# Both layernorm normalisations moved from ScalarE to VectorE, with the bias buffers and their semaphores removed

A Trainium2 kernel in raw Bass, reviewed for correctness before it was run.

## The reference

~~~python
import numpy as np
import jax
import jax.numpy as jnp
def _softmax(x, axis=-1):
    return jax.nn.softmax(x, axis=axis)
def _gelu(x):
    return jax.nn.gelu(x, approximate=True)
def _silu(x):
    return jax.nn.silu(x)
def _sigmoid(x):
    return jax.nn.sigmoid(x)
def _layernorm(x, axis=-1, eps=1e-05):
    m = jnp.mean(x, axis=axis, keepdims=True)
    v = jnp.var(x, axis=axis, keepdims=True)
    return (x - m) / jnp.sqrt(v + eps)
def _scatter_add(tgt, idx, src, axis=0):
    return tgt.at[idx].add(src)
def _segment_sum(src, seg, n):
    return jax.ops.segment_sum(src, seg, n)
kernel_name = 'mk_flamingo_gated_d1_seqx_r8_a9c8e6'
def setup_inputs(seed: int=0):
    np.random.seed(seed)
    _w = jnp.asarray
    def _rec_inputs():
        import jax
        import jax.numpy as jnp
        _rk = jax.random.key(seed)
        x = -0.0003929 + 0.9999 * jax.random.normal(jax.random.fold_in(_rk, 1), (16, 128, 256), jnp.float32)
        _lenS = 128 - jax.random.randint(jax.random.fold_in(_rk, 7), (16,), 0, max(1, 128 // 4) + 1, jnp.int32)
        _lenS2 = 128 - jax.random.randint(jax.random.fold_in(_rk, 8), (16,), 0, max(1, 128 // 4) + 1, jnp.int32)
        _ctx_2048P = jax.random.normal(jax.random.fold_in(_rk, 11), (16, 16, 256), jnp.float32)
        _ctx_2048c = jax.random.dirichlet(jax.random.fold_in(_rk, 511), 0.3 * jnp.ones((16,), jnp.float32), (16, 128))
        _ctx_2048t = jnp.einsum('bsk,bkd->bsd', _ctx_2048c, _ctx_2048P)
        _ctx_2048t = _ctx_2048t * jax.lax.rsqrt(jnp.mean(jnp.square(_ctx_2048t)) + 1e-12) * 0.953939
        ctx_2048 = -0.000514642 + 1.00011 * (_ctx_2048t + 0.3 * jax.random.normal(jax.random.fold_in(_rk, 611), (16, 128, 256), jnp.float32))
        _g = jax.random.normal(jax.random.fold_in(_rk, 9001), (2, 1), jnp.float32)
        _g = jnp.sign(_g) * jnp.maximum(jnp.abs(_g), 1.0) + (_g == 0) * 1.0
        g_xattn = _g[0]
        g_ffn = _g[1]
        return (x, ctx_2048, g_xattn, g_ffn)
    x, ctx_2048, g_xattn, g_ffn = _rec_inputs()
    def _L0_xattn_setup():
        import jax, jax.numpy as jnp
        import numpy as np
        DIM = 256
        NHEADS = 32
        HEAD_DIM = DIM // NHEADS
        EPS = 1e-06
        def _rmsnorm(t):
            return t * jax.lax.rsqrt(jnp.mean(t * t, axis=-1, keepdims=True) + EPS)
        key = jax.random.key(seed)
        kx, kc, kq, kk, kv = jax.random.split(key, 5)
        x = jax.random.normal(kx, (2, 512, DIM), dtype=jnp.float32)
        context = jax.random.normal(kc, (2, 64, DIM), dtype=jnp.float32)
        std = 0.02
        Wq = jax.random.normal(kq, (DIM, DIM), dtype=jnp.float32) * std
        Wk = jax.random.normal(kk, (DIM, DIM), dtype=jnp.float32) * std
        Wv = jax.random.normal(kv, (DIM, DIM), dtype=jnp.float32) * std
        return {'x': x, 'context': context, 'Wq': Wq, 'Wk': Wk, 'Wv': Wv}
    _L0_xattn_all = _L0_xattn_setup()
    _L0_xattn_in = {k: v for k, v in _L0_xattn_all.items() if k in ('Wq', 'Wk', 'Wv')}
    del _L0_xattn_all
    def _L0_ffn_setup():
        import jax, jax.numpy as jnp
        import numpy as np
        DIM = 256
        HID = 704
        ZERO_POINT = 128.0
        def _qlinear(x, wq, scale):
            W = (wq.astype(jnp.float32) - ZERO_POINT) * scale[:, None]
            return jnp.einsum('bsd,hd->bsh', x, W)
        key = jax.random.key(seed)
        ks = jax.random.split(key, 7)
        B, S = (4, 256)
        sg = jax.random.uniform(ks[1], (HID,)) * (0.02 / np.sqrt(DIM)) + 0.0001
        su = jax.random.uniform(ks[3], (HID,)) * (0.02 / np.sqrt(DIM)) + 0.0001
        sd = jax.random.uniform(ks[5], (DIM,)) * (0.02 / np.sqrt(HID)) + 0.0001
        return {'x': jax.random.normal(ks[0], (B, S, DIM), dtype=jnp.float32), 'wq_gate': jax.random.randint(ks[2], (HID, DIM), 0, 32, dtype=jnp.int32), 's_gate': sg, 'wq_up': jax.random.randint(ks[4], (HID, DIM), 0, 32, dtype=jnp.int32), 's_up': su, 'wq_down': jax.random.randint(ks[6], (DIM, HID), 0, 32, dtype=jnp.int32), 's_down': sd}
    _L0_ffn_all = _L0_ffn_setup()
    _L0_ffn_in = {k: v for k, v in _L0_ffn_all.items() if k in ('wq_gate', 's_gate', 'wq_up', 's_up', 'wq_down', 's_down')}
    del _L0_ffn_all
    return {'x': x, 'ctx_2048': ctx_2048, 'g_xattn': g_xattn, 'g_ffn': g_ffn, 'L0_xattn_Wq': _L0_xattn_in['Wq'], 'L0_xattn_Wk': _L0_xattn_in['Wk'], 'L0_xattn_Wv': _L0_xattn_in['Wv'], 'L0_ffn_wq_gate': _L0_ffn_in['wq_gate'], 'L0_ffn_s_gate': _L0_ffn_in['s_gate'], 'L0_ffn_wq_up': _L0_ffn_in['wq_up'], 'L0_ffn_s_up': _L0_ffn_in['s_up'], 'L0_ffn_wq_down': _L0_ffn_in['wq_down'], 'L0_ffn_s_down': _L0_ffn_in['s_down']}
def reference(x, ctx_2048, g_xattn, g_ffn, L0_xattn_Wq, L0_xattn_Wk, L0_xattn_Wv, L0_ffn_wq_gate, L0_ffn_s_gate, L0_ffn_wq_up, L0_ffn_s_up, L0_ffn_wq_down, L0_ffn_s_down):
    import jax
    import jax.numpy as jnp
    def _L0_xattn_ref(x, context, Wq, Wk, Wv):
        import jax, jax.numpy as jnp
        import numpy as np
        DIM = 256
        NHEADS = 32
        HEAD_DIM = DIM // NHEADS
        EPS = 1e-06
        def _rmsnorm(t):
            return t * jax.lax.rsqrt(jnp.mean(t * t, axis=-1, keepdims=True) + EPS)
        b, n, _ = x.shape
        m = context.shape[1]
        q = x @ Wq.T
        k_raw = context @ Wk.T
        v_raw = context @ Wv.T
        q = q.reshape(b, n, NHEADS, HEAD_DIM).transpose(0, 2, 1, 3)
        kv = jnp.concatenate([k_raw, v_raw], axis=-1)
        kv = kv.reshape(b, m, NHEADS, HEAD_DIM, 2)
        k = kv[..., 0].transpose(0, 2, 1, 3)
        v = kv[..., 1].transpose(0, 2, 1, 3)
        q = _rmsnorm(q)
        k = _rmsnorm(k)
        scale = HEAD_DIM ** (-0.5)
        scores = jnp.einsum('bhnd,bhmd->bhnm', q, k) * scale
        attn = jax.nn.softmax(scores, axis=-1)
        out = jnp.einsum('bhnm,bhmd->bhnd', attn, v)
        return out.transpose(0, 2, 1, 3).reshape(b, n, NHEADS * HEAD_DIM)
    def _L0_ffn_ref(x, wq_gate, s_gate, wq_up, s_up, wq_down, s_down):
        import jax, jax.numpy as jnp
        import numpy as np
        DIM = 256
        HID = 704
        ZERO_POINT = 128.0
        def _qlinear(x, wq, scale):
            W = (wq.astype(jnp.float32) - ZERO_POINT) * scale[:, None]
            return jnp.einsum('bsd,hd->bsh', x, W)
        gate = _qlinear(x, wq_gate, s_gate)
        gate = jax.nn.silu(gate)
        up = _qlinear(x, wq_up, s_up)
        return _qlinear(gate * up, wq_down, s_down)
    x = x + jnp.tanh(g_xattn[0]) * _L0_xattn_ref(_layernorm(x, axis=-1), ctx_2048, L0_xattn_Wq, L0_xattn_Wk, L0_xattn_Wv)
    x = x + jnp.tanh(g_ffn[0]) * _L0_ffn_ref(_layernorm(x, axis=-1), L0_ffn_wq_gate, L0_ffn_s_gate, L0_ffn_wq_up, L0_ffn_s_up, L0_ffn_wq_down, L0_ffn_s_down)
    return x
_drawn_inputs = setup_inputs
def setup_inputs(seed=0):
    import zlib
    import numpy as np
    out = dict(_drawn_inputs(seed))
    spreads = {}
    factors = {'L0_ffn_s_gate': 8.0, 'L0_ffn_s_up': 8.0, 'L0_ffn_s_down': 8.0}
    for name, (base, spread) in spreads.items():
        noise = np.random.default_rng([zlib.crc32(name.encode()), seed]).standard_normal(out[name].shape)
        drawn = base * np.exp(spread * noise) if base else spread * noise
        out[name] = jnp.asarray(drawn.astype(out[name].dtype))
    for name, factor in factors.items():
        out[name] = (out[name] * factor).astype(out[name].dtype)
    return out
~~~

## The kernel before

This version passed the check below.

Parts that the change does not touch are left out, as marked.

~~~python
from contextlib import ExitStack
import concourse.bass as bass
from concourse import mybir
ALU = mybir.AluOpType
ACT = mybir.ActivationFunctionType
AX = mybir.AxisListType
F32 = mybir.dt.float32
F32R = mybir.dt.float32r
F16 = mybir.dt.float16
I32 = mybir.dt.int32
P = 128
HD = 8
LN_EPS = 1e-5
RMS_EPS = 1e-6
ZERO_POINT = 128.0
MID_SCALE = 0.375 ** 0.2
NEWTON_EXCESS = 0.001
START_SCALE = (0.5 * MID_SCALE / (1 - NEWTON_EXCESS)) ** (1 / 3)
START_BITS = 1593900416.0
ROOT_STEPS = 7
UNIT = 64.0
F32R_INTEGERS = 4096.0
BLOCK = 32
SLOTW = HD + 1
HEADS_PER_OCTET = 8
def build_program(nc, x, ctx, g_xattn, g_ffn, Wq, Wk, Wv, wq_gate, s_gate, wq_up, s_up, wq_down, s_down, out):
    B, S, D = x.shape
    HID = wq_gate.shape[0]
    H = D // HD
    KC = D // P
    NJ = -(-HID // P)
    LAST = HID - (NJ - 1) * P
    PAIRS = B // 2
    OCTETS = H // HEADS_PER_OCTET
    GROUPS = H // 4
    TOK = 2 * S
# ... lines 37 to 43 left out
    TASKS = ["turn0", "out0", "v0", "stackq0", "stackk0", "qk0", "ffn2", "ffn3", "ffn4", "ffn5", "turn1",
             "out1", "v1", "stackq1", "stackk1", "qk1", "turn2", "y0", "y1", "ffn0", "ffn1"]
    PREP = {"ffn2": 0, "ffn3": 1, "ffn4": 2, "ffn5": 3, "turn2": 4, "y0": 5, "y1": 6, "ffn0": 7, "ffn1": 8}
    NBANK = 3
# ... lines 48 to 57 left out
    FIRST, FIRST_STEADY, LAST_STEADY = -1, 2, PAIRS - 3
    def use(p, task):
        pos = TASKS.index(task)
        q = p if isinstance(p, int) else FIRST_STEADY
        n = sum(exists(i, t) for i in range(FIRST, q + 1) for k, t in enumerate(TASKS)
                if k % NBANK == pos % NBANK and (i < q or k <= pos))
        return pos % NBANK, n if isinstance(p, int) else n + len(TASKS) // NBANK * (p - FIRST_STEADY)
    BATCHES = ((0, 1), (1, 4), (4, B))
    def since(v, least):
        return v >= least if isinstance(v, int) else True
    with ExitStack() as stack:
        def sb(name, shape, dt=F32):
            return stack.enter_context(nc.sbuf_tensor(name, shape, dt))
        def sem(name):
            return stack.enter_context(nc.semaphore(name))
# ... lines 73 to 89 left out
        wide = sb("wide", [1, 1], I32)
        scales = sb("scales", [P, 3, NJ])
        half_gate = sb("half_gate", [P, NJ])
        down_scale = sb("down_scale", [P, D])
        gates = sb("gates", [P, 2])
        tanh_gates = sb("tanh_gates", [P, 2])
        ident = sb("ident", [P, P])
        ident16 = sb("ident16", [P, P], F16)
        x_stats = sb("x_stats", [P, B, 6])
        x_mean_var = sb("x_mean_var", [P, B, 2])
        x1_stats = sb("x1_stats", [P, 6])
        x1_mean_var = sb("x1_mean_var", [P, 2])
        x_bias = sb("x_bias", [P, B])
        x1_bias = sb("x1_bias", [P, 1])
        xn = sb("xn", [P, 2, D])
        x1n = sb("x1n", [P, 2, D])
        x_root = [sb(f"x_root_{part}", [P, B]) for part in ("in", "y", "xy", "v", "p")]
        root = [sb(f"root_{part}", [P, 2 * H + 1]) for part in ("in", "y", "xy", "v", "p")]
        root_in, root_y = root[0:2]
        xc_hi = sb("xc_hi", [P, 2, 2 * KC, P], F32R)
        xc_lo = sb("xc_lo", [P, 2, 2 * KC, P], F32R)
        squares = sb("squares", [P, 2 * D])
        qk_raw = sb("qk_raw", [P, 2 * H, HD])
        sums = sb("sums", [P, 2 * H])
        qk_unit = sb("qk_unit", [P, 2 * H, HD])
        qk_parts = sb("qk_parts", [P, 2 * H, 4, HD], F16)
# ... lines 116 to 131 left out
        score_ps = [stack.enter_context(nc.psum_tensor(f"score_ps{i}", [P, HEADS_PER_OCTET, P], F32)) for i in range(2)]
        pv_ps = stack.enter_context(nc.psum_tensor("pv_ps", [P, 512], F32))
        bank = [stack.enter_context(nc.psum_tensor(f"bank{i}", [P, 512], F32)) for i in range(NBANK)]
# ... lines 135 to 153 left out
        w_max_row_loaded = sem("w_max_row_loaded")
        w_turned = sem("w_turned")
        w_hi_ready = sem("w_hi_ready")
        w_lo_ready = sem("w_lo_ready")
        prep_hi = sem("prep_hi")
        filled = [sem(f"filled{i}") for i in range(NBANK)]
        drained = [sem(f"drained{i}") for i in range(NBANK)]
        ctx_turned = sem("ctx_turned")
        x_stats_ready = sem("x_stats_ready")
        x_mean_ready = sem("x_mean_ready")
        x_eps_added = sem("x_eps_added")
        x_root_steps = sem("x_root_steps")
        x_bias_ready = sem("x_bias_ready")
        x1_bias_ready = sem("x1_bias_ready")
        xn_ready = sem("xn_ready")
        stats2_ready = sem("stats2_ready")
        mean2_ready = sem("mean2_ready")
        x1n_ready = sem("x1n_ready")
        eps_added = sem("eps_added")
        root_in_ready = sem("root_in_ready")
        root_steps = sem("root_steps")
        xc_hi_ready = sem("xc_hi_ready")
        squares_ready = sem("squares_ready")
        sums_ready = sem("sums_ready")
        unit_ready = sem("unit_ready")
        qk_hi_ready = sem("qk_hi_ready")
# ... lines 180 to 194 left out
        result_ready = sem("result_ready")
        def tile_of(b):
            if isinstance(b, int):
                return x_all[:, b, :]
            return x_all[:, bass.ds(b, 1), :].rearrange("p a d -> p (a d)")
        def dram_tile(t, b):
            if isinstance(b, int):
                return t[b]
            return t[bass.ds(b, 1)].rearrange("a s d -> (a s) d")
        def w_transposed(m):
            return score_ps[m % 2][:, 0:4, :] if m < 2 else score_ps[0][:, 4:8, :]
        def head_view(n, part):
            per, first, count = ((3, 0, 8), (2, 24, 4))[part]
            return bass.AP(v_blocks, (n * H + first) * BLOCK,
                           [[2 * H * BLOCK, P], [per * BLOCK, count], [BLOCK + SLOTW, per], [1, HD]])
        def first_keys(quadrant):
# ... lines 211 to 230 left out
        def _(sp):
# ... lines 232 to 252 left out
            def iteration(p):
                for e in range(2):
# ... lines 255 to 270 left out
                    if e == 1 and (not isinstance(p, int) or p >= 2):
                        for k in range(2):
                            done = 2 * (p - 2) + k
                            sp.wait_ge(result_ready, done + 3)
                            sp.dma_start(dram_tile(out, done), tile_of(done)).then_inc(stored, 16)
            run(sp, iteration)
            sp.wait_ge(stored, 16 * B)
        @block.gpsimd
        def _(pool):
# ... lines 280 to 299 left out
            def split_qk(p, e):
# ... lines 301 to 304 left out
                nc.gpsimd.tensor_tensor(qk_parts[:, :, 1, :], qk_unit[:], qk_parts[:, :, 0, :],
                                        ALU.subtract).then_inc(qk_lo_ready, 1)
            def split_hidden(p, q, j):
                n = NJ * (p - q) + j
                pool.wait_ge(h_hi_ready, n + 1)
                r = rows(j)
                nc.gpsimd.tensor_tensor(h_lo[0:r, j, :], hidden[0:r, j % 3, :], h_hi[0:r, j, :].bitcast(F32),
                                        ALU.subtract).then_inc(h_lo_ready, 1)
            def add_attention(p, e):
                b = 2 * p + e - 1
                if has_tile(p, b):
                    k, n = use(p, f"out{e}")
                    pool.wait_ge(drained[k], n)
                    nc.gpsimd.tensor_tensor(tile_of(b), tile_of(b), attn[:], ALU.add).then_inc(x1_ready, 1)
            def add_y(p, e):
                if isinstance(p, int) and p == PAIRS + 1:
# ... lines 321 to 323 left out
                pool.wait_ge(drained[k], n)
                nc.gpsimd.tensor_tensor(y_sb[:, e, :], y_sb[:, e, :], down_scale[:], ALU.mult).then_inc(y_scaled, 1)
                pool.wait_ge(y_scaled, done + 1)
                nc.gpsimd.tensor_tensor(tile_of(done), tile_of(done), y_sb[:, e, :], ALU.add).then_inc(result_ready, 1)
            def qk_norm(p, e):
                b = 2 * p + e
                if not has_tile(p, b + 2):
                    return
                pool.wait_ge(root_steps, (ROOT_STEPS + 1) * (b + 3))
                k, m = use(p, f"qk{e}")
                pool.wait_ge(drained[k], m)
                if since(b, -1):
                    pool.wait_ge(qk_lo_ready, b + 2)
                nc.gpsimd.tensor_tensor(qk_unit[:], qk_raw[:], root_y[:, 0:2 * H].unsqueeze(2).to_broadcast([P, 2 * H, HD]),
                                        ALU.mult).then_inc(unit_ready, 1)
            def real(p, task):
                return here(p, task) and not (isinstance(p, int) and p == 0)
# ... lines 341 to 359 left out
        def _(act):
# ... lines 361 to 372 left out
            def convert_down():
                nc.scalar.activation(dn_raw[:], dn_int[:], ACT.Identity, bias=minus_zero_point[:]).then_inc(w_converted, 1)
            def exp_octet(p, e, t):
                b = 2 * p + e
# ... lines 377 to 382 left out
                nc.scalar.activation(probs[:, t % 2, :], score_ps[t % 2][:].rearrange("p h n -> p (h n)"),
                                     ACT.Exp, scale=float(HD) ** 0.5 / UNIT ** 2).then_inc(probs_ready, 1)
            def drain_pv(p, e):
                b = 2 * p + e
# ... lines 387 to 389 left out
            def drain_v(p, e):
# ... lines 391 to 401 left out
                src = bank[k][:, 24 * HD:D].rearrange("p (t i d) -> p t i d", i=2, d=HD)
                nc.scalar.activation(head_view(n, 1), src, ACT.Identity, scale=tanh_gates[:, 0:1]).then_inc(drained[k], 1)
            def turn_hi(p, e):
                b = 2 * p + e
# ... lines 406 to 425 left out
            def square(p, e):
                b = 2 * p + e
                if has_tile(p, b + 2):
                    k, m = use(p, f"qk{e}")
                    act.wait_ge(filled[k], m)
                    if since(b, -1):
                        act.wait_ge(sums_ready, b + 2)
                    nc.scalar.activation(squares[:], bank[k][:], ACT.Square).then_inc(squares_ready, 1)
            def copy_qk(p, e):
                b = 2 * p + e
                if has_tile(p, b + 2):
                    k, m = use(p, f"qk{e}")
                    act.wait_ge(filled[k], m)
                    if since(b, -1):
                        act.wait_ge(unit_ready, b + 2)
                    nc.scalar.copy(qk_raw[:].rearrange("p h d -> p (h d)"), bank[k][:]).then_inc(drained[k], 1)
            def normalize(p, e):
                b = 2 * p + e + 3
                if not has_tile(p, b):
                    return
                if isinstance(b, int):
                    batch = 1 + [b < last for first, last in BATCHES].index(True)
                    act.wait_ge(x_bias_ready, batch)
                    one = slice(b, b + 1)
                else:
                    one = bass.ds(b, 1)
                if since(b, 2):
                    k, m = use(p, "turn0") if e else use(p - 1, "turn1")
                    act.wait_ge(filled[k], m)
                nc.scalar.activation(xn[:, 1 - e, :], tile_of(b), ACT.Identity, bias=x_bias[:, one],
                                     scale=x_root[1][:, one]).then_inc(xn_ready, 1)
            def normalize2(p, e):
                b = 2 * p + e - 1
                if not has_tile(p, b):
                    return
                act.wait_ge(x1_bias_ready, b + 1)
                if since(b, 2):
                    k, m = use(p if e else p - 1, "turn2")
                    act.wait_ge(filled[k], m)
                nc.scalar.activation(x1n[:, 1 - e, :], tile_of(b), ACT.Identity, bias=x1_bias[:], scale=root_y[:, 2 * H:]).then_inc(x1n_ready, 1)
            def drain_y(p, e):
                task = f"y{e}"
                if not here(p, task):
                    return
                k, m = use(p, task)
                if isinstance(p, int) and p == 0:
                    prep(task, k, m)
                    return
                if isinstance(p, int) and p == PAIRS + 1:
                    return
                done = 2 * (p - 2) + e
                act.wait_ge(filled[k], m)
                act.wait_ge(result_ready, done + 1)
                nc.scalar.copy(y_sb[:, e, :], bank[k][:, 0:D]).then_inc(drained[k], 1)
            def tanh_chunk(p, q, j):
# ... lines 481 to 489 left out
                if isinstance(n, int) and n == 0:
                    act.wait_ge(scale_steps, 2)
                if since(n, 2):
                    act.wait_ge(silu2_ready, n - 1)
                r = rows(j)
                nc.scalar.activation(tanh_g[0:r, j % 2, :], bank[k][0:r, 0:TOK], ACT.Tanh,
                                     scale=half_gate[0:r, j:j + 1]).then_inc(tanh_g_ready, 1)
            def upper(p, q, j):
                task = f"ffn{j}"
# ... lines 499 to 516 left out
            def turn2_hi(p):
                if not here(p, "turn2"):
                    return
                k, m = use(p, "turn2")
                if isinstance(p, int) and p == 0:
                    prep("turn2", k, m)
                    return
                act.wait_ge(filled[k], m)
                nc.scalar.copy(x2_hi[:].rearrange("p c n -> p (c n)"), bank[k][:]).then_inc(x2_hi_ready, 1)
            def begin(p):
                first = isinstance(p, int) and p == FIRST
                drain_pv(p, 0)
                exp_octet(p, 0, 0)
                turn_hi(p, 0)
                if first:
                    upper_weight(2)
                    act.wait_ge(small_loaded, 16 * 7)
                    nc.scalar.activation(tanh_gates[:], gates[:], ACT.Tanh).then_inc(tanh_ready, 1)
                exp_octet(p, 0, 1)
                drain_v(p, 0)
                if not first:
                    normalize(p, 0)
                upper(p - 1, 1, 0)
                if isinstance(p, int) and p == PAIRS + 1:
                    tanh_chunk(p, 2, 2)
                upper(p - 1, 1, 1)
                stack_keys(p, 0)
            def iteration(p):
                first = isinstance(p, int) and p == FIRST
                square(p, 0)
                exp_octet(p, 0, 2)
                copy_qk(p, 0)
                if first:
                    normalize(p, 0)
                if not (isinstance(p, int) and p == PAIRS + 1):
                    tanh_chunk(p, 2, 2)
                tanh_chunk(p, 2, 3)
                exp_octet(p, 0, 3)
                upper(p, 2, 2)
                if isinstance(p, int) and p == PAIRS - 1:
                    normalize2(p, 0)
                tanh_chunk(p, 2, 4)
                if ending(p):
                    upper(p, 2, 3)
                drain_pv(p, 1)
                exp_octet(p, 1, 0)
                tanh_chunk(p, 2, 5)
                if isinstance(p, int) and p == PAIRS:
                    normalize2(p, 0)
                turn_hi(p, 1)
                exp_octet(p, 1, 1)
                if not ending(p):
                    upper(p, 2, 3)
                    normalize2(p, 0)
                upper(p, 2, 4)
                drain_v(p, 1)
                upper(p, 2, 5)
                if first:
                    convert_gate_up()
                    square(p, 1)
                    copy_qk(p, 1)
                    convert_down()
                    mask_first_keys()
                    normalize(p, 1)
                else:
                    stack_keys(p, 1)
                    normalize(p, 1)
                    square(p, 1)
                    copy_qk(p, 1)
                exp_octet(p, 1, 2)
                turn2_hi(p)
                drain_y(p, 0)
                exp_octet(p, 1, 3)
                if not (isinstance(p, int) and p == 0):
                    normalize2(p, 1)
                drain_y(p, 1)
                tanh_chunk(p, 1, 0)
                tanh_chunk(p, 1, 1)
                if isinstance(p, int) and p == 0:
                    normalize2(p, 1)
                begin(p + 1)
            upper_weight(0)
            normalize(-2, 1)
            upper_weight(1)
            begin(FIRST)
            run(act, iteration)
        @block.vector
        def _(dve):
            nc.vector.memset(root_in[:], 1.0)
            nc.vector.memset(weight_max[:], 0.0)
            nc.vector.memset(minus_zero_point[:], -ZERO_POINT).then_inc(minus_ready, 1)
            def root_chain(buffers, cols, count, before, first=1, last=ROOT_STEPS):
                r_in, y, xy, v, q = (b[:, cols] for b in buffers)
                stt = nc.vector.scalar_tensor_tensor
                steps = (
                    lambda: stt(out=xy, in0=r_in, scalar=-1.0, in1=y, op0=ALU.mult, op1=ALU.mult),
                    lambda: stt(out=v, in0=xy, scalar=1.0, in1=y, op0=ALU.mult, op1=ALU.mult),
                    lambda: stt(out=y, in0=v, scalar=3 * START_SCALE ** 2, in1=y, op0=ALU.add, op1=ALU.mult),
                    lambda: stt(out=xy, in0=r_in, scalar=1.0, in1=y, op0=ALU.mult, op1=ALU.mult),
                    lambda: stt(out=v, in0=xy, scalar=1.0, in1=y, op0=ALU.mult, op1=ALU.mult),
                    lambda: stt(out=q, in0=v, scalar=-10 / 3 * MID_SCALE ** 2, in1=v, op0=ALU.add, op1=ALU.mult),
                    lambda: stt(out=y, in0=q, scalar=5 * MID_SCALE ** 4, in1=y, op0=ALU.add, op1=ALU.mult),
                )
                for n in range(first, last + 1):
# ... lines 621 to 626 left out
            def x_means(i):
                first, last = BATCHES[i]
                dve.wait_ge(x_stats_ready, last)
                for b in range(first, last):
                    nc.vector.bn_aggr(x_mean_var[:, b, :], x_stats[:, b, :]).then_inc(x_mean_ready, 1)
                dve.wait_ge(x_mean_ready, last)
                nc.vector.tensor_scalar(x_root[0][:, first:last], x_mean_var[:, first:last, 1], LN_EPS, None,
                                        ALU.add).then_inc(x_eps_added, 1)
                dve.wait_ge(x_eps_added, i + 1)
                nc.vector.tensor_scalar(x_root[1][:, first:last].bitcast(I32), x_root[0][:, first:last].bitcast(I32), -0.5,
                                        START_BITS, ALU.mult, ALU.add).then_inc(x_root_steps, 1)
            def x_roots(i, first=1, last=ROOT_STEPS):
                root_chain(x_root, slice(*BATCHES[i]), x_root_steps, (ROOT_STEPS + 1) * i, first, last)
            def x_offsets(i):
                first, last = BATCHES[i]
                dve.wait_ge(x_root_steps, (ROOT_STEPS + 1) * (i + 1))
                nc.vector.scalar_tensor_tensor(out=x_bias[:, first:last], in0=x_mean_var[:, first:last, 0], scalar=-1.0,
                                               in1=x_root[1][:, first:last], op0=ALU.mult, op1=ALU.mult).then_inc(x_bias_ready, 1)
            def lower_weight(m):
                dve.wait_ge(w_hi_ready, m + 1)
                nc.vector.tensor_tensor(w_lo[:, :, m * D:(m + 1) * D], w_transposed(m).rearrange("p (k a) n -> p k (a n)", k=KC),
                                        w_hi[:, :, m * D:(m + 1) * D].bitcast(F32), ALU.subtract).then_inc(w_lo_ready, 1)
            x_statistics(0, 0, 1)
            x_means(0)
            x_roots(0)
            x_offsets(0)
            lower_weight(0)
            lower_weight(1)
            def wait_for_root_buffers(p, b):
                if has_tile(p, b - 1):
                    dve.wait_ge(stats2_ready, b)
                if since(b, -1) and has_tile(p, b + 1):
                    dve.wait_ge(unit_ready, b + 2)
                if since(b, 2):
                    dve.wait_ge(x1n_ready, b - 1)
            def root_inputs(p, e):
                b = 2 * p + e
                if not has_roots(p, b):
# ... lines 665 to 667 left out
                if has_tile(p, b - 1):
                    nc.vector.bn_aggr(x1_mean_var[:], x1_stats[:]).then_inc(mean2_ready, 1)
                    dve.wait_ge(mean2_ready, b)
                    nc.vector.tensor_scalar(root_in[:, 2 * H:], x1_mean_var[:, 1:2], LN_EPS, None, ALU.add).then_inc(root_in_ready, 1)
                if has_tile(p, b + 2):
                    dve.wait_ge(sums_ready, b + 3)
                    nc.vector.tensor_scalar(root_in[:, 0:2 * H], sums[:], HD * RMS_EPS, UNIT ** -2, ALU.add, ALU.mult).then_inc(eps_added, 1)
                if has_tile(p, b - 1):
                    dve.wait_ge(root_in_ready, b)
                if has_tile(p, b + 2):
                    dve.wait_ge(eps_added, b + 3)
                nc.vector.tensor_scalar(root_y[:].bitcast(I32), root_in[:].bitcast(I32), -0.5, START_BITS, ALU.mult,
                                        ALU.add).then_inc(root_steps, 1)
            def x1_offset(p, e):
                b = 2 * p + e
                if has_tile(p, b - 1):
                    dve.wait_ge(root_steps, (ROOT_STEPS + 1) * (b + 3))
                    nc.vector.scalar_tensor_tensor(out=x1_bias[:], in0=x1_mean_var[:, 0:1], scalar=-1.0, in1=root_y[:, 2 * H:],
                                                   op0=ALU.mult, op1=ALU.mult).then_inc(x1_bias_ready, 1)
            def roots(p, e, first, last):
                b = 2 * p + e
                if has_roots(p, b):
                    root_chain(root, slice(0, 2 * H + 1), root_steps, (ROOT_STEPS + 1) * (b + 2), first, last)
            def turn_lo(p, e):
                b = 2 * p + e
                if has_tile(p, b + 2):
                    k, m = use(p, f"turn{e}")
                    dve.wait_ge(filled[k], m)
                    dve.wait_ge(xc_hi_ready, b + 3)
                    nc.vector.tensor_tensor(xc_lo[:, e, :, :].rearrange("p a n -> p (a n)"), bank[k][:],
                                            xc_hi[:, e, :, :].rearrange("p a n -> p (a n)").bitcast(F32),
                                            ALU.subtract).then_inc(drained[k], 1)
            def sum_squares(p, e):
                b = 2 * p + e
# ... lines 702 to 706 left out
            def qk_upper(p, e):
# ... lines 708 to 710 left out
                dve.wait_ge(unit_ready, b + 3)
                if since(b, -1):
                    k, m = use(p, f"stackk{e}")
                    dve.wait_ge(filled[k], m)
                nc.vector.tensor_copy(qk_parts[:, :, 0, :], qk_unit[:]).then_inc(qk_hi_ready, 1)
            def qk_double(p, e):
# ... lines 717 to 721 left out
                W = HD // 2
# ... lines 723 to 762 left out
            def statistics2(p, e):
                b = 2 * p + e - 1
                if has_tile(p, b):
                    dve.wait_ge(x1_ready, b + 1)
                    nc.vector.bn_stats(x1_stats[:], tile_of(b)).then_inc(stats2_ready, 1)
            def gate(p, q, j):
                task = f"ffn{j}"
# ... lines 770 to 780 left out
                nc.vector.scalar_tensor_tensor(out=silu2[0:r, j % 2, :], in0=tanh_g[0:r, j % 2, :], scalar=1.0,
                                               in1=bank[k][0:r, 0:TOK], op0=ALU.add, op1=ALU.mult).then_inc(silu2_ready, 1)
            def up(p, q, j):
                task = f"ffn{j}"
# ... lines 785 to 790 left out
                if since(n, 3):
                    dve.wait_ge(h_lo_ready, n - 1 if j == 2 and not isinstance(p, int) else n - 2)
                nc.vector.scalar_tensor_tensor(out=hidden[0:r, j % 3, :], in0=silu2[0:r, j % 2, :], scalar=scales[0:r, 2, j:j + 1],
                                               in1=bank[k][0:r, TOK:2 * TOK], op0=ALU.mult, op1=ALU.mult).then_inc(drained[k], 1)
            def prep(task, k, m):
                part = PREP[task]
                dve.wait_ge(filled[k], m)
                dve.wait_ge(prep_hi, part + 1)
                if part < NJ:
                    r = rows(part)
                    nc.vector.tensor_tensor(gu_lo[:, part, :, :, 0:r],
                                            bank[k][:].rearrange("p (a c n) -> p a c n", a=2, c=KC)[:, :, :, 0:r],
                                            gu_hi[:, part, :, :, 0:r].bitcast(F32), ALU.subtract).then_inc(drained[k], 1)
                    return
                for a in range(2):
# ... lines 806 to 809 left out
            def turn2_lo(p):
# ... lines 811 to 818 left out
                nc.vector.tensor_tensor(x2_lo[:].rearrange("p c n -> p (c n)"), bank[k][:],
                                        x2_hi[:].rearrange("p c n -> p (c n)").bitcast(F32),
                                        ALU.subtract).then_inc(drained[k], 1)
            def prep_y(p, e):
                if isinstance(p, int) and p == 0:
                    prep(f"y{e}", *use(p, f"y{e}"))
            def add_last_pair():
                for e in range(2):
                    k, n = use(PAIRS + 1, f"y{e}")
                    dve.wait_ge(filled[k], n)
                    nc.vector.tensor_tensor(y_sb[:, e, :], bank[k][:, 0:D], down_scale[:], ALU.mult).then_inc(last_y_scaled, 1)
                for e in range(2):
                    done = B - 2 + e
                    dve.wait_ge(last_y_scaled, e + 1)
                    nc.vector.tensor_tensor(tile_of(done), tile_of(done), y_sb[:, e, :], ALU.add).then_inc(result_ready, 1)
            def scale_setup():
                dve.wait_ge(small_loaded, 16 * 7)
                for r, j0, j1 in ((P, 0, NJ - 1), (LAST, NJ - 1, NJ)):
                    nc.vector.tensor_scalar(half_gate[0:r, j0:j1], scales[0:r, 0, j0:j1], 0.5, None, ALU.mult).then_inc(scale_steps, 1)
                dve.wait_ge(scale_steps, 2)
                for r, j0, j1 in ((P, 0, NJ - 1), (LAST, NJ - 1, NJ)):
                    nc.vector.tensor_tensor(scales[0:r, 2, j0:j1], half_gate[0:r, j0:j1], scales[0:r, 1, j0:j1],
                                            ALU.mult).then_inc(scale_steps, 1)
                dve.wait_ge(tanh_ready, 1)
                nc.vector.tensor_scalar(down_scale[:], down_scale[:], tanh_gates[:, 1:2], None, ALU.mult).then_inc(scale_steps, 1)
            def widest_weight(part):
                dve.wait_ge(w_converted, 1)
                if part < 2:
                    nc.vector.tensor_reduce(weight_max[:, part:part + 1], gu_raw[:, part, 0:NJ - 1, :], AX.XY, ALU.max,
                                            apply_absolute_value=True).then_inc(w_max_steps, 1)
                    nc.vector.tensor_reduce(weight_max[0:LAST, 3 + part:4 + part], gu_raw[0:LAST, part, NJ - 1, :], AX.X, ALU.max,
                                            apply_absolute_value=True).then_inc(w_max_steps, 1)
                    return
                nc.vector.tensor_reduce(weight_max[:, 2:3], dn_raw[:], AX.XY, ALU.max, apply_absolute_value=True).then_inc(w_max_steps, 1)
                dve.wait_ge(w_max_steps, 5)
                nc.vector.tensor_reduce(weight_max[:, 5:6], weight_max[:, 0:5], AX.X, ALU.max).then_inc(w_max_steps, 1)
# ... lines 855 to 857 left out
                dve.wait_ge(w_max_steps, 7)
                nc.vector.tensor_scalar(wide[:], wide_max[:], F32R_INTEGERS, None, ALU.is_gt).then_inc(w_max_steps, 1)
            def begin(p):
                first = isinstance(p, int) and p == FIRST
                second = isinstance(p, int) and p == FIRST + 1
                out_reciprocal(p, 0)
                turn_lo(p, 0)
                if first:
                    lower_weight(2)
                    x_statistics(1, 1, 4)
                    x_means(1)
                    x_roots(1)
                    x_offsets(1)
                out_divide(p, 0)
                if second:
                    x_statistics(2, 10, B)
                stack_queries(p, 0)
                if second:
                    x_means(2)
                    widest_weight(0)
                if isinstance(p, int) and p == PAIRS:
                    gate(p, 2, 2)
                statistics2(p, 0)
            def iteration(p):
                first = isinstance(p, int) and p == FIRST
                second = isinstance(p, int) and p == FIRST + 1
                early = isinstance(p, int) and p == 0
                sum_squares(p, 0)
                root_inputs(p, 0)
                if isinstance(p, int) and p == PAIRS:
                    up(p, 2, 2)
                    roots(p, 0, 1, 2)
                    gate(p, 2, 3)
                    roots(p, 0, 3, 3)
                    up(p, 2, 3)
                    roots(p, 0, 4, 7)
                    x1_offset(p, 0)
                    gate(p, 2, 4)
                    up(p, 2, 4)
                elif second:
                    for n in range(1, ROOT_STEPS + 1):
                        roots(p, 0, n, n)
                        x_roots(2, n, n)
                    x_offsets(2)
                    gate(p, 2, 2)
                    gate(p, 2, 3)
                else:
                    roots(p, 0, 1, 5)
                    gate(p, 2, 2)
                    roots(p, 0, 6, 6)
                    up(p, 2, 2)
                    roots(p, 0, 7, 7)
                    gate(p, 2, 3)
                    x1_offset(p, 0)
                    up(p, 2, 3)
                if first:
                    turn_lo(p, 1)
                qk_upper(p, 0)
                if not (isinstance(p, int) and p == PAIRS):
                    gate(p, 2, 4)
                    up(p, 2, 4)
                gate(p, 2, 5)
                up(p, 2, 5)
                if not first:
                    turn_lo(p, 1)
                qk_double(p, 1)
                out_reciprocal(p, 1)
                out_divide(p, 1)
                if first:
# ... lines 927 to 932 left out
                    roots(p, 1, 3, 4)
                else:
                    stack_queries(p, 1)
                    if second:
                        widest_weight(1)
                        widest_weight(2)
                    statistics2(p, 1)
                    sum_squares(p, 1)
                    root_inputs(p, 1)
                    roots(p, 1, 1, 1 if early else 4)
                turn2_lo(p)
                prep_y(p, 0)
                if early:
                    roots(p, 1, 2, 4)
                if second:
                    any_wide_weight()
                roots(p, 1, 5, 7)
                x1_offset(p, 1)
                if first:
                    x_statistics(2, 4, 7)
                if second:
                    prep_y(p, 1)
                qk_upper(p, 1)
                if first:
                    x_statistics(2, 7, 10)
                gate(p, 1, 0)
                qk_double(p, 2)
                up(p, 1, 0)
                gate(p, 1, 1)
                up(p, 1, 1)
# ... lines 963 to 968 left out
        def _(pe):
# ... lines 970 to 976 left out
            def claim(p, task):
                k, m = use(p, task)
                if since(m, 2):
                    pe.wait_ge(drained[k], m - 1)
                return k
            def scores(p, e, t):
# ... lines 983 to 986 left out
                if t == 0:
                    k, m = use(p, "stackq0") if e else use(p - 1, "stackq1")
                    pe.wait_ge(drained[k], m)
                    if isinstance(b, int) and b == 0:
# ... lines 991 to 1029 left out
            def turn(p, e):
# ... lines 1031 to 1037 left out
                last.then_inc(ctx_turned, 1)
                pe.wait_ge(xn_ready, b + 3)
                for c in range(KC):
                    last = nc.tensor.transpose(bank[k][:, c * P:(c + 1) * P], xn[:, e, c * P:(c + 1) * P], ident[:])
# ... lines 1042 to 1094 left out
            def prep(task):
# ... lines 1096 to 1110 left out
                last.then_inc(filled[k], 1)
            def turn2(p):
                if not here(p, "turn2"):
                    return
                if isinstance(p, int) and p == 0:
                    return prep("turn2")
                k = claim(p, "turn2")
                pe.wait_ge(x1n_ready, 2 * p)
                for c in range(KC):
                    for e in range(2):
# ... lines 1121 to 1229 left out
INPUTS = ["x", "ctx_2048", "g_xattn", "g_ffn", "L0_xattn_Wq", "L0_xattn_Wk", "L0_xattn_Wv", "L0_ffn_wq_gate",
          "L0_ffn_s_gate", "L0_ffn_wq_up", "L0_ffn_s_up", "L0_ffn_wq_down", "L0_ffn_s_down"]
def kernel(**inputs):
# ... lines 1233 to 1237 left out
    for name in INPUTS:
        a = np.ascontiguousarray(inputs[name])
        arrays[f"{name}_dram"] = a
        args.append(nc.dram_tensor(f"{name}_dram", a.shape, mybir.dt.from_np(a.dtype), kind="ExternalInput").ap())
    x = arrays["x_dram"]
    args.append(nc.dram_tensor("out_dram", x.shape, mybir.dt.from_np(x.dtype), kind="ExternalOutput").ap())
# ... lines 1244 to 1247 left out
~~~

## The change

The two layernorm applications, `normalize` for the attention input and `normalize2` for the FFN input, move from ScalarE activations to VectorE `tensor_scalar` instructions that compute `(x - mean) * root` directly. The negated, scaled means `x_bias` and `x1_bias`, the small instructions that made them, and the semaphores `x_bias_ready` and `x1_bias_ready` are no longer needed. ScalarE, which carries the exponentials and many drains, sheds one full tile pass per normalisation. VectorE issues each `normalize2` soon after the inverse square root it uses.

~~~diff
--- before.py
+++ after.py
@@ -98,10 +98,8 @@
         x_stats = sb("x_stats", [P, B, 6])
         x_mean_var = sb("x_mean_var", [P, B, 2])
         x1_stats = sb("x1_stats", [P, 6])
         x1_mean_var = sb("x1_mean_var", [P, 2])
-        x_bias = sb("x_bias", [P, B])
-        x1_bias = sb("x1_bias", [P, 1])
         xn = sb("xn", [P, 2, D])
         x1n = sb("x1n", [P, 2, D])
         x_root = [sb(f"x_root_{part}", [P, B]) for part in ("in", "y", "xy", "v", "p")]
         root = [sb(f"root_{part}", [P, 2 * H + 1]) for part in ("in", "y", "xy", "v", "p")]
@@ -162,10 +160,8 @@
         x_stats_ready = sem("x_stats_ready")
         x_mean_ready = sem("x_mean_ready")
         x_eps_added = sem("x_eps_added")
         x_root_steps = sem("x_root_steps")
-        x_bias_ready = sem("x_bias_ready")
-        x1_bias_ready = sem("x1_bias_ready")
         xn_ready = sem("xn_ready")
         stats2_ready = sem("stats2_ready")
         mean2_ready = sem("mean2_ready")
         x1n_ready = sem("x1n_ready")
@@ -438,32 +434,8 @@
                     act.wait_ge(filled[k], m)
                     if since(b, -1):
                         act.wait_ge(unit_ready, b + 2)
                     nc.scalar.copy(qk_raw[:].rearrange("p h d -> p (h d)"), bank[k][:]).then_inc(drained[k], 1)
-            def normalize(p, e):
-                b = 2 * p + e + 3
-                if not has_tile(p, b):
-                    return
-                if isinstance(b, int):
-                    batch = 1 + [b < last for first, last in BATCHES].index(True)
-                    act.wait_ge(x_bias_ready, batch)
-                    one = slice(b, b + 1)
-                else:
-                    one = bass.ds(b, 1)
-                if since(b, 2):
-                    k, m = use(p, "turn0") if e else use(p - 1, "turn1")
-                    act.wait_ge(filled[k], m)
-                nc.scalar.activation(xn[:, 1 - e, :], tile_of(b), ACT.Identity, bias=x_bias[:, one],
-                                     scale=x_root[1][:, one]).then_inc(xn_ready, 1)
-            def normalize2(p, e):
-                b = 2 * p + e - 1
-                if not has_tile(p, b):
-                    return
-                act.wait_ge(x1_bias_ready, b + 1)
-                if since(b, 2):
-                    k, m = use(p if e else p - 1, "turn2")
-                    act.wait_ge(filled[k], m)
-                nc.scalar.activation(x1n[:, 1 - e, :], tile_of(b), ACT.Identity, bias=x1_bias[:], scale=root_y[:, 2 * H:]).then_inc(x1n_ready, 1)
             def drain_y(p, e):
                 task = f"y{e}"
                 if not here(p, task):
                     return
@@ -533,10 +505,8 @@
                     act.wait_ge(small_loaded, 16 * 7)
                     nc.scalar.activation(tanh_gates[:], gates[:], ACT.Tanh).then_inc(tanh_ready, 1)
                 exp_octet(p, 0, 1)
                 drain_v(p, 0)
-                if not first:
-                    normalize(p, 0)
                 upper(p - 1, 1, 0)
                 if isinstance(p, int) and p == PAIRS + 1:
                     tanh_chunk(p, 2, 2)
                 upper(p - 1, 1, 1)
@@ -545,30 +515,23 @@
                 first = isinstance(p, int) and p == FIRST
                 square(p, 0)
                 exp_octet(p, 0, 2)
                 copy_qk(p, 0)
-                if first:
-                    normalize(p, 0)
                 if not (isinstance(p, int) and p == PAIRS + 1):
                     tanh_chunk(p, 2, 2)
                 tanh_chunk(p, 2, 3)
                 exp_octet(p, 0, 3)
                 upper(p, 2, 2)
-                if isinstance(p, int) and p == PAIRS - 1:
-                    normalize2(p, 0)
                 tanh_chunk(p, 2, 4)
                 if ending(p):
                     upper(p, 2, 3)
                 drain_pv(p, 1)
                 exp_octet(p, 1, 0)
                 tanh_chunk(p, 2, 5)
-                if isinstance(p, int) and p == PAIRS:
-                    normalize2(p, 0)
                 turn_hi(p, 1)
                 exp_octet(p, 1, 1)
                 if not ending(p):
                     upper(p, 2, 3)
-                    normalize2(p, 0)
                 upper(p, 2, 4)
                 drain_v(p, 1)
                 upper(p, 2, 5)
                 if first:
@@ -576,28 +539,21 @@
                     square(p, 1)
                     copy_qk(p, 1)
                     convert_down()
                     mask_first_keys()
-                    normalize(p, 1)
                 else:
                     stack_keys(p, 1)
-                    normalize(p, 1)
                     square(p, 1)
                     copy_qk(p, 1)
                 exp_octet(p, 1, 2)
                 turn2_hi(p)
                 drain_y(p, 0)
                 exp_octet(p, 1, 3)
-                if not (isinstance(p, int) and p == 0):
-                    normalize2(p, 1)
                 drain_y(p, 1)
                 tanh_chunk(p, 1, 0)
                 tanh_chunk(p, 1, 1)
-                if isinstance(p, int) and p == 0:
-                    normalize2(p, 1)
                 begin(p + 1)
             upper_weight(0)
-            normalize(-2, 1)
             upper_weight(1)
             begin(FIRST)
             run(act, iteration)
         @block.vector
@@ -636,21 +592,31 @@
                 nc.vector.tensor_scalar(x_root[1][:, first:last].bitcast(I32), x_root[0][:, first:last].bitcast(I32), -0.5,
                                         START_BITS, ALU.mult, ALU.add).then_inc(x_root_steps, 1)
             def x_roots(i, first=1, last=ROOT_STEPS):
                 root_chain(x_root, slice(*BATCHES[i]), x_root_steps, (ROOT_STEPS + 1) * i, first, last)
-            def x_offsets(i):
-                first, last = BATCHES[i]
-                dve.wait_ge(x_root_steps, (ROOT_STEPS + 1) * (i + 1))
-                nc.vector.scalar_tensor_tensor(out=x_bias[:, first:last], in0=x_mean_var[:, first:last, 0], scalar=-1.0,
-                                               in1=x_root[1][:, first:last], op0=ALU.mult, op1=ALU.mult).then_inc(x_bias_ready, 1)
+            def normalize(p, e):
+                b = 2 * p + e + 3
+                if not has_tile(p, b):
+                    return
+                if isinstance(b, int):
+                    batch = 1 + [b < last for first, last in BATCHES].index(True)
+                    dve.wait_ge(x_root_steps, (ROOT_STEPS + 1) * batch)
+                    one = slice(b, b + 1)
+                else:
+                    one = bass.ds(b, 1)
+                if since(b, 2):
+                    k, m = use(p, "turn0") if e else use(p - 1, "turn1")
+                    dve.wait_ge(filled[k], m)
+                nc.vector.tensor_scalar(xn[:, 1 - e, :], tile_of(b), x_mean_var[:, one, 0], x_root[1][:, one],
+                                        ALU.subtract, ALU.mult).then_inc(xn_ready, 1)
             def lower_weight(m):
                 dve.wait_ge(w_hi_ready, m + 1)
                 nc.vector.tensor_tensor(w_lo[:, :, m * D:(m + 1) * D], w_transposed(m).rearrange("p (k a) n -> p k (a n)", k=KC),
                                         w_hi[:, :, m * D:(m + 1) * D].bitcast(F32), ALU.subtract).then_inc(w_lo_ready, 1)
             x_statistics(0, 0, 1)
             x_means(0)
             x_roots(0)
-            x_offsets(0)
+            normalize(-2, 1)
             lower_weight(0)
             lower_weight(1)
             def wait_for_root_buffers(p, b):
                 if has_tile(p, b - 1):
@@ -677,14 +643,18 @@
                 if has_tile(p, b + 2):
                     dve.wait_ge(eps_added, b + 3)
                 nc.vector.tensor_scalar(root_y[:].bitcast(I32), root_in[:].bitcast(I32), -0.5, START_BITS, ALU.mult,
                                         ALU.add).then_inc(root_steps, 1)
-            def x1_offset(p, e):
-                b = 2 * p + e
-                if has_tile(p, b - 1):
-                    dve.wait_ge(root_steps, (ROOT_STEPS + 1) * (b + 3))
-                    nc.vector.scalar_tensor_tensor(out=x1_bias[:], in0=x1_mean_var[:, 0:1], scalar=-1.0, in1=root_y[:, 2 * H:],
-                                                   op0=ALU.mult, op1=ALU.mult).then_inc(x1_bias_ready, 1)
+            def normalize2(p, e):
+                b = 2 * p + e - 1
+                if not has_tile(p, b):
+                    return
+                dve.wait_ge(root_steps, (ROOT_STEPS + 1) * (b + 4))
+                if since(b, 2):
+                    k, m = use(p if e else p - 1, "turn2")
+                    dve.wait_ge(filled[k], m)
+                nc.vector.tensor_scalar(x1n[:, 1 - e, :], tile_of(b), x1_mean_var[:, 0:1], root_y[:, 2 * H:],
+                                        ALU.subtract, ALU.mult).then_inc(x1n_ready, 1)
             def roots(p, e, first, last):
                 b = 2 * p + e
                 if has_roots(p, b):
                     root_chain(root, slice(0, 2 * H + 1), root_steps, (ROOT_STEPS + 1) * (b + 2), first, last)
@@ -866,9 +836,8 @@
                     lower_weight(2)
                     x_statistics(1, 1, 4)
                     x_means(1)
                     x_roots(1)
-                    x_offsets(1)
                 out_divide(p, 0)
                 if second:
                     x_statistics(2, 10, B)
                 stack_queries(p, 0)
@@ -877,8 +846,9 @@
                     widest_weight(0)
                 if isinstance(p, int) and p == PAIRS:
                     gate(p, 2, 2)
                 statistics2(p, 0)
+                normalize(p, 0)
             def iteration(p):
                 first = isinstance(p, int) and p == FIRST
                 second = isinstance(p, int) and p == FIRST + 1
                 early = isinstance(p, int) and p == 0
@@ -890,16 +860,15 @@
                     gate(p, 2, 3)
                     roots(p, 0, 3, 3)
                     up(p, 2, 3)
                     roots(p, 0, 4, 7)
-                    x1_offset(p, 0)
+                    normalize2(p, 0)
                     gate(p, 2, 4)
                     up(p, 2, 4)
                 elif second:
                     for n in range(1, ROOT_STEPS + 1):
                         roots(p, 0, n, n)
                         x_roots(2, n, n)
-                    x_offsets(2)
                     gate(p, 2, 2)
                     gate(p, 2, 3)
                 else:
                     roots(p, 0, 1, 5)
@@ -907,9 +876,9 @@
                     roots(p, 0, 6, 6)
                     up(p, 2, 2)
                     roots(p, 0, 7, 7)
                     gate(p, 2, 3)
-                    x1_offset(p, 0)
+                    normalize2(p, 0)
                     up(p, 2, 3)
                 if first:
                     turn_lo(p, 1)
                 qk_upper(p, 0)
@@ -946,9 +915,10 @@
                     roots(p, 1, 2, 4)
                 if second:
                     any_wide_weight()
                 roots(p, 1, 5, 7)
-                x1_offset(p, 1)
+                normalize2(p, 1)
+                normalize(p, 1)
                 if first:
                     x_statistics(2, 4, 7)
                 if second:
                     prep_y(p, 1)
~~~

## The check

The check is the build for the chip, then a run in the instruction-level simulator with its race detector on. The run must end, and the outputs must be finite and agree with the reference within bounds. The ways it can end:

A. it passes
B. a data race: two accesses to the same memory (SBUF, PSUM or DRAM) that nothing orders, a PSUM bank conflict among them
C. a semaphore race: a wait that different increments can meet, or an increment or clear that is not ordered with a wait and can change what the wait sees
D. deadlock or hang: instructions wait on each other for ever, whether the build finds the cycle, the simulator stops, or the run times out
E. NaN or inf turns up in an output or on the way
F. wrong values: finite, but they differ from the reference by more than the check allows
G. a read of memory that was never written or still holds another tile's data, or an access out of bounds
H. the build refuses the kernel: no space, an operand or instruction that the hardware rules do not allow, or a check of the builder such as low-precision accumulation
I. the chip stops the program with an error

## The review, before the run

**Order of tiles.** `normalize` handles b = 2p+e+3.
- VectorE issues b=0 in the preamble, b=1 in `begin(-1)`, b=2 in `iteration(-1)`, b=3 in `begin(0)`, and so on without gaps. PE's `pe.wait_ge(xn_ready, b + 3)` therefore still means the tile it transposes.
- `normalize2` handles b=0 at (0,1), b=1 at (1,0), up to B-1 at (PAIRS,0). `pe.wait_ge(x1n_ready, 2 * p)` also keeps its meaning.
- The `second` branch has no `normalize2(p, 0)`, but there b=-1 is not a tile.

**Statistics read on the same engine.**
- Each batch adds 1+7 to `x_root_steps`, giving 8, 16 and 24. The new wait is 8·batch: b=0 needs 8, b=1..3 need 16, b≥4 need 24.
- `x_roots(2)` finishes inside `iteration(0)` before `normalize(0, 1)` (b=4). Loop trips with a register b need no wait, because b=4 and b=5 have already waited for 24.
- `x_mean_var` is covered by `dve.wait_ge(x_mean_ready, last)`.
- For `normalize2`, 8·(b+4) with b=2p+e-1 equals the old 8·(2p+e+3). `x1_mean_var` is covered by the `mean2_ready` wait in `root_inputs`.

**Reuse of the statistics.** `x1_mean_var` and `root_y` are now held until `normalize2` itself has read them. The next `root_inputs` overwrites them. The existing `dve.wait_ge(x1n_ready, b - 1)` says tiles through b-2 are normalised, which is exactly the previous reader.

**Reuse of `xn` and `x1n`.** The slot is 1-e.
- Tile 2p+4 waits for `turn0(p)`, which read tile 2p+2. Tile 2p+3 waits for `turn1(p-1)`, which read 2p+1.
- Tile 2p of `x1n` waits for `turn2(p)`, and tile 2p-1 waits for `turn2(p-1)`. All match the earlier readers.

**Source tile.** VectorE has already waited for the x loads in `x_statistics` and for `x1_ready` in `statistics2`. The pool's later in-place writes still follow through PE.

**Deadlock.** The new `filled` waits add no dependency on VectorE. `turn_lo(p,0)`, `turn_lo(p-1,1)`, `turn2_lo(p)` and `turn2_lo(p-1)` have already waited for the same fills.
- Tile 2p+3 is made at the end of `begin(p)`, after work depending on PE through `turn0`, `out0` and `stackq0`. PE needs it at `turn1(p)`, after ffn5.
- Tile 2p+4 precedes `gate(p, 1, 0)`, and PE needs it at `turn0(p+1)`.
- In the start-up, `normalize(-2, 1)` precedes `lower_weight(0)` and needs no PE result.

**Ordering that ScalarE used to carry.** This deserves the least trust. `xn_ready` and `x1n_ready` previously implied that earlier ScalarE work was done, including `convert_down` and `mask_first_keys`.
- The weight preparations in pair 0 follow `qk0(0)`. Its claim of bank 2 waits for the `v0(0)` drain, and `drain_v(0,0)` comes after the conversions in ScalarE order.
- Stacked keys reach PE through SP's DMAs into `k_masked` and the `km_loaded` wait in `scores`. The first tile has its own branch in `scores`, partly omitted.
- `square`, `copy_qk`, `tanh_chunk`, `drain_y` and `turn2_hi` keep explicit waits or follow a PE fill. None relied on the removed bias waits.

**Build.** `x_mean_var[:, one, 0]` and `x_root[1][:, one]` are [P,1] fp32 scalars of one dtype, as the Trainium skill page on VectorE requires. Register-offset scalars worked on ScalarE. On VectorE they are new in the shown code, a small risk. All SBUF operands start at partition 0, and no PSUM operand is added.

**Numerics.** `(x - mean) * root` replaces `x * root - mean * root` in fp32. The roots are unchanged, so the difference is rounding only.

A 83%, B 5%, C 1%, D 3%, E 1%, F 2%, G 1%, H 3%, I 1%.

Forecast: A

## The result

The version passed the check. It also gave the right result on a Trainium2 chip.

## An earlier try

An earlier version of this change failed with a data race:

~~~text
RaceCondition: Single-core race (core 0)
READ(root_y) without proper synchronization with prior op WRITE(root_y) which is DVE instruction #155, but this READ is only synchronized with DVE instructions through #154.
Prior Instruction I-1368 : DVE TensorScalarPtr wait:S[root_steps]>=31 out=[dt.float32@root_y_set:[[65, 128], [1, 65]]] in=[dt.float32@root_p_set:[[65, 128], [1, 65]], 2.2813662820995213, dt.float32@root_y_set:[[65, 128], [1, 65]]] op0=AluOpType.add reverse0=False op1=AluOpType.mult reverse1=False apply_transpose=False is_tensor_scalar_addr=False is_scalar_tensor_tensor=True is_tensor_tensor_scan=False negate_second_output=False  update:S[root_steps]++1
Current Instruction I-1370 : DVE TensorScalarPtr wait:S[root_steps]>=24 out=[dt.float32@x1n_set:[[512, 128], [1, 256]]] in=[dt.float32@x_all_set:[[4096, 128], [1, 256]], dt.float32@x1_mean_var_set:[[2, 128], [1, 1]], dt.float32@root_y_set+64:[[65, 128], [1, 1]]] op0=AluOpType.subtract reverse0=False op1=AluOpType.mult reverse1=False apply_transpose=False is_tensor_scalar_addr=False is_scalar_tensor_tensor=False is_tensor_tensor_scan=False negate_second_output=False  update:S[x1n_ready]++1
~~~

From that version to this one:

~~~diff
--- before.py
+++ after.py
@@ -642,19 +642,19 @@
                     dve.wait_ge(root_in_ready, b)
                 if has_tile(p, b + 2):
                     dve.wait_ge(eps_added, b + 3)
                 nc.vector.tensor_scalar(root_y[:].bitcast(I32), root_in[:].bitcast(I32), -0.5, START_BITS, ALU.mult,
                                         ALU.add).then_inc(root_steps, 1)
             def normalize2(p, e):
                 b = 2 * p + e - 1
                 if not has_tile(p, b):
                     return
-                dve.wait_ge(root_steps, (ROOT_STEPS + 1) * (b + 3))
+                dve.wait_ge(root_steps, (ROOT_STEPS + 1) * (b + 4))
                 if since(b, 2):
                     k, m = use(p if e else p - 1, "turn2")
                     dve.wait_ge(filled[k], m)
                 nc.vector.tensor_scalar(x1n[:, 1 - e, :], tile_of(b), x1_mean_var[:, 0:1], root_y[:, 2 * H:],
                                         ALU.subtract, ALU.mult).then_inc(x1n_ready, 1)
             def roots(p, e, first, last):
                 b = 2 * p + e
                 if has_roots(p, b):
                     root_chain(root, slice(0, 2 * H + 1), root_steps, (ROOT_STEPS + 1) * (b + 2), first, last)
~~~

## Which parts matter

Each of these was run through the same check:

- the change without its part at lines 102 to 465 (from `x_bias = sb("x_bias", [P, B])`) of the kernel before: passed the check

## Why

The move puts producer and consumer of each inverse root on one engine. Where ScalarE used to wait on a bias semaphore, VectorE must now wait on its own root chain. That wait is the riskiest place, and the earlier try decides it.

**The `root_steps` wait.** One round b' = 2p+e adds eight to `root_steps`: one in `root_inputs` and seven in `root_chain`. The base is `(ROOT_STEPS + 1) * (b + 2)`, so the round ends at 8·(b'+3). The old `x1_offset` had b = 2p+e and waited for `(b + 3)`. `normalize2` has `b = 2 * p + e - 1`, so the same count is `(b + 4)`.

The earlier try kept `(b + 3)`. For b = 0, issued at p = 0, e = 1, that is 24, the value in the tool message. The prior write waits for 31 and raises the count to 32. Its scalar 2.28… is `5 * MID_SCALE ** 4`, so it is the seventh step, the last write of `root_y`.

VectorE was already synchronized through #154. The wait for 24 therefore ordered nothing new, and only the final step was left open. With `(b + 4)` the wait is 32, and changing that line alone turned the race into a pass.

Program order on VectorE does not make such a read safe. The Trainium skill's page "VectorE: DVE Perf Modes" reports stale per-partition scalars between consecutive same-engine instructions without a semaphore. One step further, `(b + 5)`, would wait for increments that the same queue issues later, and would hang (not run).

**The `x_root_steps` wait.** Each batch adds 8, and `dve.wait_ge(x_root_steps, (ROOT_STEPS + 1) * batch)` asks for 8, 16 or 24. Tile 4 is the first to need 24. It is made by `normalize(0, 1)`, after the `second` branch of `iteration(0)` has issued `x_roots(2, n, n)` for every n. The register trips come later and need no further wait.

**The means.** `dve.wait_ge(x_mean_ready, last)` and `dve.wait_ge(mean2_ready, b)` stand before the roots in VectorE order, so the subtracted scalars are settled.

**Overwriting `root_y` and `x1_mean_var`.** Round b' overwrites what tile b'-2 read. `dve.wait_ge(x1n_ready, b - 1)` in `wait_for_root_buffers` counts tiles 0 to b'-2, which is enough. The line that calls it is left out above.

**Overwriting `xn` and `x1n`.** The `filled` waits moved with the code, from `act` to `dve`. Tile 2p+3 waits for `turn1` of p-1 and tile 2p+4 for `turn0` of p, the transposes that read the same slot two tiles before. `turn_lo` has already waited for the same fills, and `turn2_lo`, whose waits are left out above, reads the bank that the same fill wrote, so they add no cycle.

**The removals.** With the buffers, semaphores and ScalarE definitions at lines 102 to 465 left in, the version also passed. Those deletions are tidying: the calls were already gone and nothing depended on the freed space.

**Not settled.** No run tests the slot-reuse waits, the `x_root_steps` multiplier or the placement of the calls by leaving one out. Their safety is a count from the code together with the overall pass. No timing is shown, so nothing says whether the move is faster.

## On a chip

Little stays open for correctness: the version gave the right result on a Trainium2 chip as well as passing the simulator. Whether the earlier try's race would have shown as wrong numbers there is not shown. The skill page's measurement of stale same-engine scalars makes it plausible.

## The review in hindsight

The forecast was right. The deciding step was "For `normalize2`, 8·(b+4) with b=2p+e-1 equals the old 8·(2p+e+3)." It compares the counts after putting both functions on the same index, and that is exactly what the earlier try got wrong.

The review also counted the `x_root_steps` batches and checked the second use of the statistics buffers. The pass agrees with both.

Its ranking can be faulted mildly. It named the ordering that ScalarE used to carry as the place that "deserves the least trust" and gave the `root_steps` multiplier one sentence. The only failure shown lies at that multiplier. The review did not say that a same-engine wait one round too low orders nothing here, or that the seventh root step would then be unordered.

## What to carry to other kernels

When a wait moves into a function whose index is defined differently, put both counts in the same base variable and work out one trip in numbers. When a consumer moves to its producer's own engine, keep a semaphore wait that reaches the producer's last increment. A count from the previous round can be met long before and order nothing, as the earlier try showed for the last step of the root chain.
